# A change to a kernel

A Trainium2 kernel in Tile for eight cores. Each change is traced through the code before it is run; then its result is given, and at the end why.

## The inputs

From the reference program:

~~~python
kernel_name = 'mk_macaron_d1_jaxref_r2_cab18e'
~~~

The reference program's inputs, by name, type and shape, before any split over the cores:

~~~text
L0_attn_inp: bfloat16 [4, 2048, 512]
L0_attn_W_in: bfloat16 [512, 2048]
L0_attn_conv_w: bfloat16 [4, 1, 1024]
L0_attn_conv_b: bfloat16 [1024]
L0_attn_W_x: bfloat16 [1024, 32]
L0_attn_W_dt: bfloat16 [1024, 1024]
L0_attn_b_dt: bfloat16 [1024]
L0_attn_W_out: bfloat16 [1024, 512]
L0_attn_A: bfloat16 [1024, 16]
L0_attn_D: bfloat16 [1024]
L0_ffn_W_r: bfloat16 [512, 512]
L0_ffn_W_k: bfloat16 [512, 512]
L0_ffn_W_v: bfloat16 [512, 512]
L0_ffn_mu_r: bfloat16 [512]
L0_ffn_mu_k: bfloat16 [512]
~~~

## The kernel

This version passes the check below. Lines that stand in the diff are not repeated here, as marked.

~~~python
import numpy as np
# ... lines 2 to 8 stand in the diff
ACT = mybir.ActivationFunctionType
ALU = mybir.AluOpType
DR = bass.MemoryType.DRAM
PS = bass.MemoryType.PSUM
T = 2048
FCH = [(0, 512), (512, 512), (1024, 512), (1536, 256), (1792, 256)]
MCH = [(0, 384), (384, 512), (896, 512), (1408, 384), (1792, 256)]
NF, NM = len(FCH), len(MCH)
def y_pieces(c):
    s, n = MCH[c]
    out = []
    for f, (fs, fn) in enumerate(FCH):
        h = fn // 2
        for r in range(2):
            a, b = max(s, fs + r * h), min(s + n, fs + r * h + h)
            if a < b:
                out.append((f, r, a - s, a - fs - r * h, b - a))
    return out
NS = 16
def input_shard_spec():
    return {
        "L0_attn_inp": (("core_a", "core_b"), None, None),
        "L0_attn_conv_w": (None, None, "hbm"),
        "L0_attn_conv_b": ("hbm",),
        "L0_attn_W_dt": (None, "hbm"),
        "L0_attn_b_dt": ("hbm",),
        "L0_attn_A": ("hbm", None),
        "L0_attn_D": ("hbm",),
    }
def kernel(tc, ins, outs):
    K(tc, ins, outs).run()
class K:
    def __init__(self, tc, ins, outs):
        self.tc, self.nc, self.ins, self.out = tc, tc.nc, ins, outs[0]
    def run(self):
        tc, nc = self.tc, self.nc
        from contextlib import ExitStack
        with ExitStack() as st:
            pool = lambda name, bufs, **k: st.enter_context(tc.tile_pool(name=name, bufs=bufs, **k))
            self.cst = pool("cst", 1)
            self.w = pool("work", 2)
            self.dram = pool("dram", 1, space=DR)
            self.pm = {"A": pool("pmA", 2, space=PS), "B": pool("pmB", 2, space=PS)}
            self.pb = pool("pb", 3, space=PS)
            self.py = pool("py", 1, space=PS)
            self.pid = nc.sync.partition_id()
            self.r = self.pid % 2
            d = self.dram
            self.xh_d = [d.tile([128, 4, FCH[f][1]], BF16, name=f"xh{f}") for f in range(NF)]
            self.u_d = [d.tile([2, 128, 4 * n], BF16, name=f"ud{c}") for c, (s, n) in enumerate(MCH)]
            self.y_d = [d.tile([2, 128, 4, n // 2], BF16, name=f"yd{f}") for f, (s, n) in enumerate(FCH)]
            self.h_d = [d.tile([128, 4], BF16, name=f"hd{c}") for c in range(NF)]
            self.o_d = [d.tile([8, 128, (n // 256) * 512], BF16, name=f"od{c}") for c, (s, n) in enumerate(FCH)]
            self.res_d = [d.tile([n // 2, 512], F32, name=f"res{f}") for f, (s, n) in enumerate(FCH)]
            self.ct_d = [d.tile([NS, n], BF16, name=f"ctd{c}") for c, (s, n) in enumerate(MCH)]
            shared = [t[:] for t in self.xh_d + self.u_d + self.y_d + self.h_d + self.o_d]
            nsem = NF + NM + NM + NF + NF
            with tc.collective(replica_groups=[list(range(8))], shared_outs=shared, sems=nsem) as cc:
                self.cc = cc
                sems = list(cc.sems)
                take = lambda k: [sems.pop(0) for _ in range(k)]
# ... lines 70 to 92 stand in the diff
        for it in items[:self.LB]:
            self.bv(it)
        for k, it in enumerate(items):
            if k + self.LA < len(items):
                self.exp(items[k + self.LA])
            if k + self.LB < len(items):
                self.bv(items[k + self.LB])
            self.item(it)
            self.acc += (MCH[it[0]][1] + 50) / 562
            while self.acc >= 1:
# ... lines 103 to 108 stand in the diff
    def tick(self):
        self.now += 1
        due = [e for e in self.events if e[0] <= self.now]
# ... lines 112 to 130 stand in the diff
            n += 1
            self.tick()
        if n:
            print("chunk", c, "late by", n)
    def pair_send(self, sem, make):
        tc, cc = self.tc, self.cc
        for arm in tc.SwitchCoreId([mybir.EngineType.Pool], n=128):
            me = arm.pa.phys
            rank = arm.logical % 2
            tr = []
            for dst_rank in range(2):
                sds = make(rank, dst_rank)
                pa = PhysicalAddress.from_phys((me & ~1) | ((me & 1) ^ rank ^ dst_rank))
                for i, sd in enumerate(sds):
                    e = 8 // len(sds)
                    tr.append(remote_transfer(
                        dst_ids=[DstId(rid=pa.rid, pnc=pa.pnc)],
                        dma_engine_mask=((1 << e) - 1) << (8 * dst_rank + e * i),
                        remote_sem=(sem[dst_rank] if isinstance(sem, tuple) else sem).sem,
                        src=sd[0], dst=sd[1]))
# ... lines 151 to 209 stand in the diff
            nc.tensor.transpose(ps[:, k * H:(k + 1) * H], hxn[0:H, k * 128:(k + 1) * 128], self.idb[0:H, 0:H])
# ... lines 211 to 216 stand in the diff
            nc.sync.dma_start(t[:], src)
            return t
        Win = ins["L0_attn_W_in"]
        self.wx_in = mat(c.tile([128, 4, 512], BF16, name="winx"), Win[:, bass.ds(r * 512, 512)].rearrange("(k p) m -> p k m", p=128))
        self.wz_in = mat(c.tile([128, 4, 512], BF16, name="winz"), Win[:, bass.ds(r * 512 + 1024, 512)].rearrange("(k p) m -> p k m", p=128))
# ... lines 222 to 227 stand in the diff
        nc.vector.tensor_copy(self.A[:], ab[:])
        self.bdt = vec("L0_attn_b_dt", 4)
        self.cb = vec("L0_attn_conv_b", 4)
        Df = vec("L0_attn_D", 4)
        cwb = c.tile([128, 4, 4], BF16, name="cwb")
        for j in range(4):
            nc.sync.dma_start(cwb[:, j, :], ins["L0_attn_conv_w"][j, 0, :].rearrange("(k p) -> p k", p=128))
        cw = c.tile([128, 4, 4], F32, name="cw")
        nc.vector.tensor_copy(cw[:], cwb[:])
        self.cdiag = c.tile([128, 4, 4, 128], BF16, name="cdiag")
        self.ddiag = c.tile([128, 4, 128], BF16, name="ddiag")
        for ct in range(4):
            for j in range(4):
                nc.vector.tensor_scalar(self.cdiag[:, ct, j, :], self.idb[:], cw[:, j, ct:ct + 1], None, ALU.mult)
            yield 1
            nc.vector.tensor_scalar(self.ddiag[:, ct, :], self.idb[:], Df[:, ct:ct + 1], None, ALU.mult)
        yield 1
        self.carry = c.tile([128, 4, NS], F32, name="carry")
        nc.vector.memset(self.carry[:], 0.0)
        self.xhalo = c.tile([128, 4, 4], BF16, name="xhalo")
        self.zero4 = c.tile([128, 4], BF16, name="zero4")
        nc.vector.memset(self.zero4[:], 0.0)
    def ln_stats(self, xs, p=128):
        nc, w = self.nc, self.w
        k = len(xs)
        mv = w.tile([128, 2, 2], F32, tag="mv", name="mv")
        for i, x in enumerate(xs):
            bs = w.tile([128, 6], F32, tag="bs", name="bs")
            nc.vector.bn_stats(bs[0:p, :], x)
            nc.vector.bn_aggr(mv[0:p, i, :], bs[0:p, :])
        nm = w.tile([128, 4], F32, tag="nm", name="nm")
        nc.vector.tensor_scalar(nm[0:p, 0:k], mv[0:p, 0:k, 1], 1e-5, None, ALU.add)
        nc.vector.tensor_scalar(nm[0:p, 2:2 + k], mv[0:p, 0:k, 0], -1.0, None, ALU.mult)
        rs = w.tile([128, 4], F32, tag="rs", name="rs", bufs=4)
        nc.gpsimd.tensor_tensor(rs[0:p, 0:k], nm[0:p, 0:k], self.mh[0:p, 0:k], ALU.pow)
        nc.gpsimd.tensor_tensor(rs[0:p, 2:2 + k], nm[0:p, 2:2 + k], rs[0:p, 0:k], ALU.mult)
        return rs
    def ln_apply(self, x, rs, i, p=128):
        o = self.w.tile([128, 512], BF16, tag="lno", name="lno", bufs=2)
        self.nc.scalar.activation(o[0:p, :], x, ACT.Identity, bias=rs[0:p, 2 + i:3 + i], scale=rs[0:p, i:i + 1])
        return o
    def mm(self, Q, dt=F32):
        return self.pm[Q].tile([128, 512], dt, tag="mm", name="mm" + Q)
    def transpose_to(self, Q, dst3, src):
        nc = self.nc
# ... lines 273 to 318 stand in the diff
        x = self.w.tile([128, 2, 512], BF16, tag="f1x", name="f1x", bufs=1)
        inp = self.ins["L0_attn_inp"]
        self.nc.sync.dma_start(x[:, 0:h // 128, :], inp[0, bass.ds(self.r * h + fs, h), :].rearrange("(i p) d -> p i d", p=128))
        return x
    def F1(self, f, Q):
        nc, w = self.nc, self.w
        h = FCH[f][1] // 2
        nt = h // 128
        if f == 0:
            x = self.x0
        else:
            x = self.f1_load(f)
# ... lines 331 to 337 stand in the diff
            nc.gpsimd.tensor_tensor(x1s[i][:], x1s[i][:], x[:, i, :], ALU.add)
# ... lines 339 to 353 stand in the diff
        self.fin_x.add(f)
        yield 1
    def load_xh(self, dst, lo, hi):
        for f, (fs, fn) in enumerate(FCH):
            a, b = max(lo, fs), min(hi, fs + fn)
            if a < b:
                self.nc.sync.dma_start(dst[:, :, a - lo:b - lo], self.xh_d[f][:, :, a - fs:b - fs])
    def M(self, c, Q):
        nc, w = self.nc, self.w
        s, n = MCH[c]
        nb = n // 128
        first, last = c == 0, c == NM - 1
        lo, hi = (0 if first else s + 2), min(T, s + n + 2)
        nn = hi - lo
        off = lo - s
        while c >= 2 and c - 2 not in self.fin_y:
            yield 1
        while not all(f in self.fin_x for f, (fs, fn) in enumerate(FCH) if fs < hi):
# ... lines 372 to 457 stand in the diff
            cb = w.tile([128, 4, 512], BF16, tag="Cb", name="Cb", bufs=6)
            nc.sync.dma_start(cb[:, :, 0:n], self.ct_d[c][4 * g:4 * g + 4, :].unsqueeze(0).to_broadcast([128, 4, n]))
            Cb.append(cb)
        self.st[c] = dict(u=u, z=z, delta=delta, vT=vT, dB=dB, Cb=Cb)
        yield 1
    def exp(self, it):
        c, ct, si = it
        self.need(c)
        n = MCH[c][1]
        S = self.st[c]
        a = self.w.tile([128, 512], F32, tag="a", name="a", bufs=5)
        self.nc.scalar.activation(a[:, 0:n], S["delta"][:, ct, 0:n], ACT.Exp, scale=self.A[:, ct, si:si + 1])
        S["a", ct, si] = a
    def bv(self, it):
        c, ct, si = it
        S = self.st[c]
        b = self.pb.tile([128, 512], F32, tag="b", name="b")
        for tb in range(MCH[c][1] // 128):
            self.nc.tensor.matmul(b[:, tb * 128:(tb + 1) * 128], S["vT"][ct][:, tb * 128:(tb + 1) * 128], S["dB"][tb][:, si, :], start=True, stop=True)
        S["b", ct, si] = b
    def item(self, it):
        c, ct, si = it
        nc, w = self.nc, self.w
        n = MCH[c][1]
        S = self.st[c]
        g, q = si // 4, si % 4
        if q == 0:
            S["h4"] = w.tile([128, 4, 512], BF16, tag="h4", name="h4", bufs=4)
        h4 = S["h4"]
        init = 0.0 if c == 0 else self.carry[:, ct, si:si + 1]
        nc.vector.tensor_tensor_scan(h4[:, q, 0:n], S.pop(("a", ct, si))[:, 0:n], S.pop(("b", ct, si))[:, 0:n], init, ALU.mult, ALU.add)
        if q < 3:
            return
        if c < NM - 1:
            nc.gpsimd.tensor_copy(self.carry[:, ct, 4 * g:4 * g + 4], h4[:, :, n - 1])
        nc.gpsimd.tensor_tensor(h4[:, :, 0:n], h4[:, :, 0:n], S["Cb"][g][:, :, 0:n], ALU.mult)
        self.at(self.LY, lambda: self.ysum(c, ct, g, h4))
    def ysum(self, c, ct, g, h4):
        nc = self.nc
        n = MCH[c][1]
        S = self.st[c]
        if g == 0:
            S["y"] = self.py.tile([128, 512], F32, tag="y", name="yps")
        y = S["y"]
        for q in range(4):
            nc.tensor.matmul(y[:, 0:n], self.idb[:], h4[:, q, 0:n], start=(g == 0 and q == 0), stop=False)
# ... lines 504 to 510 stand in the diff
        z = self.st[c]["z"]
# ... lines 512 to 517 stand in the diff
        self.pair_send(self.s_y[c], mk)
# ... lines 519 to 524 stand in the diff
            return [(z4[:], self.h_d[0][:])] if rank == dr == 0 else []
        self.pair_send((self.s_h[0], None), mk)
    def F2(self, f, Q):
        nc, w = self.nc, self.w
        s, n = FCH[f]
        h = n // 2
        nt = h // 128
        while not all(c in self.fin_y for c in range(NM) if MCH[c][0] < s + n):
            yield 1
        yield 5
        ym = w.tile([128, 8, 256], BF16, tag="ym", name="ym", bufs=1)
        for rr in range(2):
            nc.sync.dma_start(ym[:, rr * 4:rr * 4 + 4, 0:h], self.y_d[f][rr])
# ... lines 538 to 552 stand in the diff
            if rank == dr or (rank == 1 and f == NF - 1):
                return []
# ... lines 555 to 563 stand in the diff
        def fin(i, th, ps):
            t = w.tile([128, 512], F32, tag="x1", name="x1", bufs=1)
            nc.vector.scalar_tensor_tensor(t[:], th[:], 1.0, ps[:], ALU.add, ALU.mult)
# ... lines 567 to 576 stand in the diff
~~~

## The check

Each version is built for the chip and then run in the instruction-level simulator with its race detector on. The run must end, and the outputs must be finite and agree with the reference within bounds. A version can fail by a data race, a semaphore race, a deadlock, NaN or inf, wrong values, a read of memory that it has not written, or a refusal by the build. The simulator fills memory that was never written with NaN and refuses most reads of bytes that still belong to an earlier tile. Tile gives a tile its slot at its first write; tiles of one tag take their slots in the order in which the code first writes them, while other ready work may be reordered; a deadlock over slots is found when the kernel is built.

## Change 1, to the kernel above

~~~diff
--- before.py
+++ after.py
@@ -2,7 +2,7 @@
 import concourse.bass as bass
 import concourse.tile as tile
 from concourse import mybir
-from concourse.libnrt import PhysicalAddress
+from concourse.libnrt import PhysicalAddress, get_dma_mask_from_physical, logical_to_physical_core_id
 from concourse.kernels.custom_comms.operand import DstId, remote_transfer
 F32 = mybir.dt.float32
 BF16 = mybir.dt.bfloat16
@@ -70,23 +70,29 @@
                 self.s_x, self.s_u, self.s_y, self.s_h, self.s_o = take(NF), take(NM), take(NM), take(NF), take(NF)
                 with tc.manual_schedule(engines={mybir.EngineType.Activation, mybir.EngineType.PE, mybir.EngineType.DVE, mybir.EngineType.Pool, mybir.EngineType.SP}):
                     self.body()
-    LA, LB, LY = 3, 2, 7
+    LA, LB, LY = 5, 2, 7
+    RATE = 1600
     def body(self):
         self.st, self.fin_x, self.fin_y = {}, set(), set()
         self.events, self.now, self.acc = [], 0, 0.0
-        self.consts_f()
-        self.q = {"A": [self.consts_m()], "B": [self.F1(0, "B")]}
+        self.cols = self.credit = 0
+        self.turn = 0
+        c = self.consts_f()
+        next(c)
+        self.q = {"A": [c, self.consts_m()], "B": [self.F1(0, "B")]}
         self.wait = {"A": 0, "B": 0}
         while self.q["B"]:
-            self.pump()
+            self.credit = 1 << 20
+            self.tick()
         while self.q["A"]:
-            self.pump()
+            self.credit = 1 << 20
+            self.tick()
         self.halo_send0()
         self.q = {"A": [self.M(0, "A")], "B": [self.F1(1, "B")]}
-        while self.q["A"] or self.q["B"]:
-            self.pump()
+        while self.q["A"]:
+            self.tick()
         self.q["A"] = [self.M(c, "A") for c in range(1, NM)]
-        self.q["B"] = [self.F1(f, "B") for f in range(2, NF)] + [self.F2(f, "B") for f in range(NF)]
+        self.q["B"] += [self.F1(f, "B") for f in range(2, NF)] + [self.F2(f, "B") for f in range(NF)]
         items = [(c, ct, si) for c in range(NM) for ct in range(4) for si in range(NS)]
         for it in items[:self.LA]:
             self.exp(it)
@@ -103,6 +109,7 @@
                 self.acc -= 1
                 self.tick()
         while self.q["A"] or self.q["B"] or self.events:
+            self.credit = 1 << 20
             self.tick()
     def at(self, lag, fn):
         self.events.append((self.now + lag, fn))
@@ -112,19 +119,24 @@
         self.events = [e for e in self.events if e[0] > self.now]
         for _, fn in due:
             fn()
-        self.pump()
-    def pump(self, keys="AB"):
-        for k in keys:
+        self.credit = min(self.credit + self.RATE, max(self.credit, 2 * self.RATE))
+        self.turn ^= 1
+        for k in ("AB", "BA")[self.turn]:
             self.wait[k] -= 1
-            if self.wait[k] > 0:
+            q = self.q[k]
+            if self.wait[k] > 0 or self.credit <= 0:
                 continue
-            q = self.q[k]
+            self.cols = 0
             while q:
                 try:
                     self.wait[k] = next(q[0]) or 1
                     break
                 except StopIteration:
                     q.pop(0)
+            self.credit -= self.cols
+    def mul(self, out, lhsT, rhs, n, **k):
+        self.nc.tensor.matmul(out, lhsT, rhs, **k)
+        self.cols += n
     def need(self, c):
         n = 0
         while c not in self.st:
@@ -151,59 +163,64 @@
             if tr:
                 cc.remote_dma_fused(tr)
     def consts_f(self):
-        nc, c, ins = self.nc, self.cst, self.ins
+        nc, c, ins, w = self.nc, self.cst, self.ins, self.w
         r = self.r
-        ident_np = np.eye(128, dtype=np.float32)
-        idf = self.w.tile([128, 128], F32, tag="x1", name="idf", bufs=1)
-        nc.sync.dma_start(idf[:], nc.inline_tensor(ident_np, name="ident_f")[:])
+        self.x0 = self.f1_load(0)
+        wn = {}
+        for nm in ("r", "k", "v"):
+            wn[nm] = w.tile([128, 4, 512], BF16, tag="h4", name="wnat", bufs=4)
+            nc.sync.dma_start(wn[nm][:], ins["L0_ffn_W_" + nm][:, :].rearrange("(a p) c -> p a c", p=128))
+        idf = w.tile([128, 128], F32, tag="x1", name="idf", bufs=1)
+        nc.scalar.dma_start(idf[:], nc.inline_tensor(np.eye(128, dtype=np.float32), name="ident_f")[:])
+        def vec(name, k, dt=F32, eng=nc.sync):
+            t = c.tile([128, k], BF16, name=name + "_b")
+            eng.dma_start(t[:], ins[name][:].rearrange("(k p) -> p k", p=128))
+            t2 = c.tile([128, k], F32, name=name + "_f")
+            nc.vector.tensor_copy(t2[:], t[:])
+            return t2
+        self.vec = vec
+        H = 8
+        hx = w.tile([H, 512], BF16, tag="lno", name="hx", bufs=2)
+        nc.vector.memset(hx[:], 0.0)
+        self.mh = c.tile([128, 4], F32, name="mh")
+        nc.vector.memset(self.mh[:], -0.5)
+        inp = ins["L0_attn_inp"]
+        for f, (fs, fn) in enumerate(FCH):
+            h = fn // 2
+            row = r * (h - 1) if f == 0 else r * h + (fs - 1)
+            nc.sync.dma_start(hx[f:f + 1, :], inp[0, bass.ds(row, 1), :])
         self.idb = c.tile([128, 128], BF16, name="idb")
         nc.vector.tensor_copy(self.idb[:], idf[:])
         rm = c.tile([128, 1], F32, name="rmask")
         rtab = nc.inline_tensor(np.repeat(np.arange(8) % 2, 128).astype(np.float32).reshape(8, 128, 1), name="rtab")
         nc.sync.dma_start(rm[:], rtab[bass.ds(self.pid, 1), :, :].rearrange("a p f -> (a p) f"))
         self.rmask = rm
-        self.mh = c.tile([128, 4], F32, name="mh")
-        nc.vector.memset(self.mh[:], -0.5)
-        self.x0 = self.f1_load(0)
-        def vec(name, k, dt=F32):
-            t = c.tile([128, k], BF16, name=name + "_b")
-            nc.sync.dma_start(t[:], ins[name][:].rearrange("(k p) -> p k", p=128))
-            if dt is BF16:
-                return t
-            t2 = c.tile([128, k], F32, name=name + "_f")
-            nc.vector.tensor_copy(t2[:], t[:])
-            return t2
-        self.vec = vec
-        mu = {"r": vec("L0_ffn_mu_r", 4), "k": vec("L0_ffn_mu_k", 4)}
+        mu = {"r": vec("L0_ffn_mu_r", 4, eng=nc.scalar), "k": vec("L0_ffn_mu_k", 4, eng=nc.scalar)}
         self.fw = {}
-        for nm in ("r", "k", "v"):
-            wn = self.w.tile([128, 4, 512], BF16, tag="ua", name="wnat", bufs=1)
-            nc.sync.dma_start(wn[:], ins["L0_ffn_W_" + nm][:, :].rearrange("(a p) c -> p a c", p=128))
+        def prep(nm):
             if nm == "v":
                 wt = c.tile([128, 4, 512], BF16, name="wvT")
+                self.fw[nm] = wt
             else:
                 w1 = c.tile([128, 4, 512], BF16, name=f"w{nm}1")
                 w2 = c.tile([128, 4, 512], BF16, name=f"w{nm}2")
+                self.fw[nm] = (w1, w2)
                 om = c.tile([128, 4], F32, name=f"om{nm}")
                 nc.vector.tensor_scalar(om[:], mu[nm][:], -1.0, 1.0, ALU.mult, ALU.add)
             for k in range(4):
-                ps = self.pm["AB"[k % 2]].tile([128, 512], BF16, tag="mm", name="psT")
+                ps = self.pm["A"].tile([128, 512], BF16, tag="mm", name="psT") if k % 2 else self.pb.tile([128, 512], BF16, tag="b", name="psT")
                 for a in range(4):
-                    nc.tensor.transpose(ps[:, a * 128:(a + 1) * 128], wn[:, a, k * 128:(k + 1) * 128], self.idb[:])
+                    nc.tensor.transpose(ps[:, a * 128:(a + 1) * 128], wn[nm][:, a, k * 128:(k + 1) * 128], self.idb[:])
                 if nm == "v":
-                    nc.vector.tensor_scalar(wt[:, k, :], ps[:], 0.25, None, ALU.mult)
+                    if k % 2:
+                        nc.vector.tensor_scalar(wt[:, k, :], ps[:], 0.25, None, ALU.mult)
+                    else:
+                        nc.scalar.activation(wt[:, k, :], ps[:], ACT.Copy, scale=0.25)
                 else:
                     nc.vector.tensor_scalar(w1[:, k, :], ps[:], mu[nm][:, k:k + 1], None, ALU.mult)
                     nc.scalar.activation(w2[:, k, :], ps[:], ACT.Identity, scale=om[:, k:k + 1])
-            self.fw[nm] = wt if nm == "v" else (w1, w2)
-        H = 8
-        hx = self.w.tile([H, 512], BF16, tag="lno", name="hx")
-        nc.vector.memset(hx[:], 0.0)
-        inp = ins["L0_attn_inp"]
-        for f, (fs, fn) in enumerate(FCH):
-            h = fn // 2
-            row = r * (h - 1) if f == 0 else r * h + (fs - 1)
-            nc.sync.dma_start(hx[f:f + 1, :], inp[0, bass.ds(row, 1), :])
+        self.rs0 = self.ln_stats([self.x0[:, i, :] for i in range(FCH[0][1] // 256)])
+        prep("r")
         hxn = self.ln_apply(hx[:], self.ln_stats([hx[:]], H), 0, H)
         ps = self.pm["A"].tile([128, 512], BF16, tag="mm", name="psT")
         for k in range(4):
@@ -211,6 +228,12 @@
         self.f1halo = c.tile([128, 4, H], BF16, name="f1halo")
         nc.vector.tensor_copy(self.f1halo[:].rearrange("p k f -> p (k f)"), ps[:, 0:4 * H])
         nc.vector.tensor_scalar(self.f1halo[:, :, 0], self.f1halo[:, :, 0], self.rmask[:], None, ALU.mult)
+        yield 1
+        yield 2
+        prep("k")
+        yield 2
+        prep("v")
+        yield 1
     def consts_m(self):
         nc, c, ins, r, vec = self.nc, self.cst, self.ins, self.r, self.vec
         def mat(t, src):
@@ -222,6 +245,7 @@
         self.wdt = mat(c.tile([128, 8, 512], BF16, name="wdt"), ins["L0_attn_W_dt"][:, :].rearrange("(k p) m -> p k m", p=128))
         self.wxp = mat(c.tile([128, 8, 32], BF16, name="wxp"), ins["L0_attn_W_x"][:, :].rearrange("(k p) m -> p k m", p=128))
         self.wout = mat(c.tile([128, 8, 512], BF16, name="wout"), ins["L0_attn_W_out"][:, :].rearrange("(k p) m -> p k m", p=128))
+        yield 1
         ab = mat(c.tile([128, 4, NS], BF16, name="Ab"), ins["L0_attn_A"][:, :].rearrange("(k p) s -> p k s", p=128))
         yield 1
         self.A = c.tile([128, 4, NS], F32, name="Af")
@@ -273,46 +297,59 @@
         ps = self.mm(Q, BF16)
         for k in range(4):
             nc.tensor.transpose(ps[:, k * 128:(k + 1) * 128], src[:, k * 128:(k + 1) * 128], self.idb[:])
-        nc.scalar.activation(dst3, ps[:].rearrange("p (k t) -> p k t", k=4), ACT.Copy)
-    def norm_T(self, Q, xs, dst):
-        rs = self.ln_stats(xs)
-        yield 6
+        self.cols += 512
+        self.at(1, lambda: nc.scalar.activation(dst3, ps[:].rearrange("p (k t) -> p k t", k=4), ACT.Copy))
+    def norm_T(self, Q, xs, dst, rs=None, post=None):
+        if rs is None:
+            rs = self.ln_stats(xs)
+            yield 7
         for i, x in enumerate(xs):
             o = self.ln_apply(x, rs, i)
-            yield 1
+            yield 2
             self.transpose_to(Q, dst(i), o)
-            yield 1
+            if post:
+                post(i, o)
+            yield 1
+        yield 1
     def ffn(self, Q, xT, h, fin):
         nc, w = self.nc, self.w
         nt = h // 128
         wr1, wr2 = self.fw["r"]
+        ths = []
+        def tanh(th, ps):
+            self.at(1, lambda: nc.scalar.activation(th[:], ps[:], ACT.Tanh, scale=0.5))
+        for i in range(nt):
+            ps = self.mm(Q)
+            for k in range(4):
+                self.mul(ps[:], xT[:, k, 1 + 128 * i:129 + 128 * i], wr1[:, k, :], 512, start=(k == 0), stop=False)
+                self.mul(ps[:], xT[:, k, 128 * i:128 + 128 * i], wr2[:, k, :], 512, start=False, stop=(k == 3))
+                if k == 1:
+                    yield 1
+            th = w.tile([128, 512], BF16, tag="th", name="th", bufs=2)
+            tanh(th, ps)
+            ths.append(th)
+            yield 1
+        ka = w.tile([128, 4, 256], BF16, tag="ka", name="ka", bufs=1)
         wk1, wk2 = self.fw["k"]
-        ths = []
-        for i in range(nt):
-            ps = self.mm(Q)
-            for k in range(4):
-                nc.tensor.matmul(ps[:], xT[:, k, 1 + 128 * i:129 + 128 * i], wr1[:, k, :], start=(k == 0), stop=False)
-                nc.tensor.matmul(ps[:], xT[:, k, 128 * i:128 + 128 * i], wr2[:, k, :], start=False, stop=(k == 3))
-            th = w.tile([128, 512], BF16, tag="th", name="th", bufs=2)
-            nc.scalar.activation(th[:], ps[:], ACT.Tanh, scale=0.5)
-            ths.append(th)
-            yield 1
-        ka = w.tile([128, 4, 256], BF16, tag="ka", name="ka", bufs=1)
-        for m in range(4):
-            ps = self.mm(Q)
-            for k in range(4):
-                nc.tensor.matmul(ps[:, 0:h], wk1[:, k, m * 128:(m + 1) * 128], xT[:, k, 1:1 + h], start=(k == 0), stop=False)
-                nc.tensor.matmul(ps[:, 0:h], wk2[:, k, m * 128:(m + 1) * 128], xT[:, k, 0:h], start=False, stop=(k == 3))
+        def relu2(m, ps):
             kr = w.tile([128, 256], BF16, tag="kr", name="kr", bufs=1)
             nc.scalar.activation(kr[:, 0:h], ps[:, 0:h], ACT.Relu)
             nc.scalar.activation(ka[:, m, 0:h], kr[:, 0:h], ACT.Square)
-            yield 1
+        for m in range(4):
+            ps = self.mm(Q)
+            for k in range(4):
+                self.mul(ps[:, 0:h], wk1[:, k, m * 128:(m + 1) * 128], xT[:, k, 1:1 + h], h, start=(k == 0), stop=False)
+                self.mul(ps[:, 0:h], wk2[:, k, m * 128:(m + 1) * 128], xT[:, k, 0:h], h, start=False, stop=(k == 3))
+            self.at(1, lambda m=m, ps=ps: relu2(m, ps))
+            yield 1
+        yield 1
         for i in range(nt):
             ps = self.mm(Q)
             for m in range(4):
-                nc.tensor.matmul(ps[:], ka[:, m, 128 * i:128 * i + 128], self.fw["v"][:, m, :], start=(m == 0), stop=(m == 3))
-            fin(i, ths[i], ps)
-            yield 1
+                self.mul(ps[:], ka[:, m, 128 * i:128 * i + 128], self.fw["v"][:, m, :], 512, start=(m == 0), stop=(m == 3))
+            self.at(2, lambda i=i, ps=ps: fin(i, ths[i], ps))
+            yield 1
+        yield 2
     def f1_load(self, f):
         fs, fn = FCH[f]
         h = fn // 2
@@ -331,7 +368,7 @@
             yield 4
         xT = w.tile([128, 4, 257], BF16, tag="xT", name="xT", bufs=1)
         nc.vector.tensor_copy(xT[:, :, 0], self.f1halo[:, :, f])
-        yield from self.norm_T(Q, [x[:, i, :] for i in range(nt)], lambda i: xT[:, :, 1 + 128 * i:129 + 128 * i])
+        yield from self.norm_T(Q, [x[:, i, :] for i in range(nt)], lambda i: xT[:, :, 1 + 128 * i:129 + 128 * i], rs=self.rs0 if f == 0 else None)
         x1s = [w.tile([128, 512], F32, tag="x3", name="x1", bufs=2) for i in range(nt)]
         def fin(i, th, ps):
             nc.vector.scalar_tensor_tensor(x1s[i][:], th[:], 1.0, ps[:], ALU.add, ALU.mult)
@@ -339,15 +376,11 @@
         yield from self.ffn(Q, xT, h, fin)
         yield 4
         x2T = w.tile([128, 4, h], BF16, tag=f"x2T{h}", name="x2T", bufs=1)
-        rs = self.ln_stats([x[:] for x in x1s])
-        yield 6
-        for i in range(nt):
-            o = self.ln_apply(x1s[i][:], rs, i)
-            yield 1
-            self.transpose_to(Q, x2T[:, :, 128 * i:128 * i + 128], o)
+        def post(i, o):
             nc.gpsimd.tensor_tensor(x1s[i][:], x1s[i][:], o[:], ALU.add)
             nc.sync.dma_start(self.res_d[f][128 * i:128 * i + 128, :], x1s[i][:])
-            yield 1
+        yield from self.norm_T(Q, [x[:] for x in x1s], lambda i: x2T[:, :, 128 * i:128 * i + 128], post=post)
+        yield 1
         xh = self.xh_d[f]
         self.pair_send(self.s_x[f], lambda rank, dr: [(x2T[:], xh[:, :, rank * h:rank * h + h])])
         self.cc.wait_inc(self.s_x[f], 16, acquire=[xh[:]])
@@ -372,86 +405,110 @@
             yield 1
         if c > 0:
             yield 4
-        xm = w.tile([128, 4, 516], BF16, tag="xm", name="xm", bufs=1)
+        xm = w.tile([128, 4, 516], BF16, tag="ua", name="xm", bufs=1)
         self.load_xh(xm, s, hi)
-        yield 4
+        yield 5
         base = 1 if first else 3
         xss = []
+        def evx(ct, xs, ps):
+            nc.scalar.activation(xs[:, base:base + nn], ps[:, 0:nn], ACT.Copy)
+        def halo(ct, xs):
+            if not last:
+                nc.vector.tensor_copy(self.xhalo[:, ct, 0:3], xs[:, n:n + 3])
         for ct in range(4):
             xs = w.tile([128, 516], BF16, tag="xs", name="xs", bufs=4)
             if first:
                 nc.vector.memset(xs[:, 0:1], 0.0)
             else:
                 nc.vector.tensor_copy(xs[:, 0:3], self.xhalo[:, ct, 0:3])
-            ps = self.mm(Q)
-            for k in range(4):
-                nc.tensor.matmul(ps[:, 0:nn], self.wx_in[:, k, ct * 128:(ct + 1) * 128], xm[:, k, off:off + nn], start=(k == 0), stop=(k == 3))
-            nc.scalar.activation(xs[:, base:base + nn], ps[:, 0:nn], ACT.Copy)
             if last:
                 nc.vector.memset(xs[:, base + nn:base + nn + 2], 0.0)
-            else:
-                nc.vector.tensor_copy(self.xhalo[:, ct, 0:3], xs[:, n:n + 3])
+            ps = self.mm(Q)
+            for k in range(4):
+                self.mul(ps[:, 0:nn], self.wx_in[:, k, ct * 128:(ct + 1) * 128], xm[:, k, off:off + nn], nn, start=(k == 0), stop=(k == 3))
+            self.at(1, lambda ct=ct, xs=xs, ps=ps: evx(ct, xs, ps))
+            self.at(4, lambda ct=ct, xs=xs: halo(ct, xs))
             xss.append(xs)
             yield 1
         z = w.tile([128, 4, 512], BF16, tag="z", name="z")
+        u = w.tile([128, 4, 512], BF16, tag="u", name="u")
         for ct in range(4):
             ps = self.mm(Q)
+            for j in range(4):
+                self.mul(ps[:, 0:n], self.cdiag[:, ct, j, :], xss[ct][:, j:j + n], n, start=(j == 0), stop=(j == 3))
+            self.at(1, lambda ct=ct, ps=ps: nc.scalar.activation(u[:, ct, 0:n], ps[:, 0:n], ACT.Identity, bias=self.cb[:, ct:ct + 1]))
+            yield 1
+        for ct in range(4):
+            ps = self.mm(Q)
             for k in range(4):
-                nc.tensor.matmul(ps[:, 0:n], self.wz_in[:, k, ct * 128:(ct + 1) * 128], xm[:, k, 0:n], start=(k == 0), stop=(k == 3))
-            nc.scalar.activation(z[:, ct, 0:n], ps[:, 0:n], ACT.Copy)
-            yield 1
-        u = w.tile([128, 4, n], BF16, tag="u", name="u")
-        for ct in range(4):
-            ps = self.mm(Q)
-            for j in range(4):
-                nc.tensor.matmul(ps[:, 0:n], self.cdiag[:, ct, j, :], xss[ct][:, j:j + n], start=(j == 0), stop=(j == 3))
-            nc.scalar.activation(u[:, ct, 0:n], ps[:, 0:n], ACT.Silu, bias=self.cb[:, ct:ct + 1])
+                self.mul(ps[:, 0:n], self.wz_in[:, k, ct * 128:(ct + 1) * 128], xm[:, k, 0:n], n, start=(k == 0), stop=(k == 3))
+            self.at(1, lambda ct=ct, ps=ps: nc.scalar.activation(z[:, ct, 0:n], ps[:, 0:n], ACT.Copy))
+            yield 1
+        yield 1
+        nc.scalar.activation(u[:, :, 0:n], u[:, :, 0:n], ACT.Silu)
         nc.scalar.activation(z[:, :, 0:n], z[:, :, 0:n], ACT.Silu)
         ud = self.u_d[c]
-        self.pair_send(self.s_u[c], lambda rank, dr: [(u[:].rearrange("p k t -> p (k t)"), ud[rank])])
+        yield 1
+        self.pair_send(self.s_u[c], lambda rank, dr: [(u[:, k, 0:n], ud[rank, :, k * n:(k + 1) * n]) for k in range(4)])
         self.cc.wait_inc(self.s_u[c], 16, acquire=[ud[:]])
+        yield 5
         ua = w.tile([128, 8, 512], BF16, tag="ua", name="ua", bufs=1)
         for rr in range(2):
             nc.sync.dma_start(ua[:, rr * 4:rr * 4 + 4, 0:n], ud[rr].rearrange("p (k t) -> p k t", k=4))
-        yield 9
+        yield 5
         ps = self.mm(Q)
         for k in range(8):
-            nc.tensor.matmul(ps[0:2 * NS, 0:n], self.wxp[:, k, :], ua[:, k, 0:n], start=(k == 0), stop=(k == 7))
+            self.mul(ps[0:2 * NS, 0:n], self.wxp[:, k, :], ua[:, k, 0:n], n, start=(k == 0), stop=(k == 7))
+            if k == 3:
+                yield 1
         bc = w.tile([2 * NS, 512], BF16, tag="bc", name="bc", bufs=1)
+        yield 1
         nc.scalar.activation(bc[:, 0:n], ps[0:2 * NS, 0:n], ACT.Copy)
-        nc.sync.dma_start(self.ct_d[c][:], bc[NS:2 * NS, 0:n])
-        yield 2
-        ps = self.mm(Q, BF16)
-        for tb in range(nb):
-            nc.tensor.transpose(ps[:, tb * NS:(tb + 1) * NS], bc[0:NS, tb * 128:(tb + 1) * 128], self.idb[0:NS, 0:NS])
         bt = w.tile([128, 4, NS], F32, tag="bt", name="bt")
-        nc.scalar.activation(bt[:, 0:nb, :], ps[:, 0:nb * NS].rearrange("p (b s) -> p b s", s=NS), ACT.Copy)
-        yield 1
         delta = w.tile([128, 4, 512], BF16, tag="delta", name="delta")
         dB = []
+        def btr():
+            nc.sync.dma_start(self.ct_d[c][:], bc[NS:2 * NS, 0:n])
+            ps = self.mm(Q, BF16)
+            for tb in range(nb):
+                nc.tensor.transpose(ps[:, tb * NS:(tb + 1) * NS], bc[0:NS, tb * 128:(tb + 1) * 128], self.idb[0:NS, 0:NS])
+            self.at(1, lambda: nc.scalar.activation(bt[:, 0:nb, :], ps[:, 0:nb * NS].rearrange("p (b s) -> p b s", s=NS), ACT.Copy))
+        def diag(tb):
+            db = w.tile([128, NS, 128], BF16, tag="dB", name="dB", bufs=8)
+            nc.gpsimd.affine_select(out=db[:], in_=bt[:, tb, :].unsqueeze(2).to_broadcast([128, NS, 128]), pattern=[[0, NS], [1, 128]],
+                                    base=0, channel_multiplier=-1, compare_op=ALU.is_equal, fill=0.0)
+            dB.append(db)
+        for tb in range(nb):
+            self.at(7 + 4 * tb, lambda tb=tb: diag(tb))
         for ct in range(4):
             ps = self.mm(Q)
             for k in range(8):
-                nc.tensor.matmul(ps[:, 0:n], self.wdt[:, k, ct * 128:(ct + 1) * 128], ua[:, k, 0:n], start=(k == 0), stop=(k == 7))
-            nc.scalar.activation(delta[:, ct, 0:n], ps[:, 0:n], ACT.Identity, bias=self.bdt[:, ct:ct + 1])
-            if ct < nb:
-                db = w.tile([128, NS, 128], BF16, tag="dB", name="dB", bufs=8)
-                nc.gpsimd.affine_select(out=db[:], in_=bt[:, ct, :].unsqueeze(2).to_broadcast([128, NS, 128]), pattern=[[0, NS], [1, 128]],
-                                        base=0, channel_multiplier=-1, compare_op=ALU.is_equal, fill=0.0)
-                dB.append(db)
-            yield 2
+                self.mul(ps[:, 0:n], self.wdt[:, k, ct * 128:(ct + 1) * 128], ua[:, k, 0:n], n, start=(k == 0), stop=(k == 7))
+                if k == 3:
+                    yield 1
+            self.at(1, lambda ct=ct, ps=ps: nc.scalar.activation(delta[:, ct, 0:n], ps[:, 0:n], ACT.Identity, bias=self.bdt[:, ct:ct + 1]))
+            yield 1
+            if ct == 1:
+                btr()
+                yield 1
+        yield 1
         nc.scalar.activation(delta[:, :, 0:n], delta[:, :, 0:n], ACT.Softplus)
-        yield 1
+        yield 5
         vT = []
-        for ct in range(4):
-            v = w.tile([128, 512], BF16, tag="v", name="v", bufs=1)
-            nc.vector.tensor_tensor(v[:, 0:n], delta[:, ct, 0:n], u[:, ct, 0:n], ALU.mult)
+        def tr(ct, v):
             ps = self.mm(Q, BF16)
             for tb in range(nb):
                 nc.tensor.transpose(ps[:, tb * 128:(tb + 1) * 128], v[:, tb * 128:(tb + 1) * 128], self.idb[:])
             vt = w.tile([128, 512], BF16, tag="vT", name="vT", bufs=6)
-            nc.scalar.activation(vt[:, 0:n], ps[:, 0:n], ACT.Copy)
+            self.at(1, lambda: nc.scalar.activation(vt[:, 0:n], ps[:, 0:n], ACT.Copy))
             vT.append(vt)
+        for ct in range(4):
+            v = w.tile([128, 512], BF16, tag="v", name="v", bufs=1)
+            nc.vector.tensor_tensor(v[:, 0:n], delta[:, ct, 0:n], u[:, ct, 0:n], ALU.mult)
+            self.at(1, lambda ct=ct, v=v: tr(ct, v))
+            yield 2
+        yield 2
+        while len(dB) < nb:
             yield 1
         Cb = []
         for g in range(4):
@@ -504,7 +561,7 @@
         if g < 3:
             return
         nc.tensor.matmul(y[:, 0:n], self.ddiag[:, ct, :], S["u"][:, ct, 0:n], start=False, stop=True)
-        self.at(1, lambda: self.gate(c, ct, y))
+        self.at(2, lambda: self.gate(c, ct, y))
     def gate(self, c, ct, y):
         nc = self.nc
         n = MCH[c][1]
@@ -512,6 +569,8 @@
         nc.vector.tensor_tensor(z[:, ct, 0:n], y[:, 0:n], z[:, ct, 0:n], ALU.mult)
         if ct < 3:
             return
+        self.at(2, lambda: self.ysend(c, z))
+    def ysend(self, c, z):
         pcs = y_pieces(c)
         def mk(rank, dr):
             return [(z[:, k, a0:a0 + ln], self.y_d[f][rank, :, k, o:o + ln]) for (f, rk, a0, o, ln) in pcs if rk == dr for k in range(4)]
@@ -519,6 +578,19 @@
         self.cc.wait_inc(self.s_y[c], 16, acquire=[self.y_d[f][:] for f in sorted({p[0] for p in pcs})])
         self.fin_y.add(c)
         del self.st[c]
+    def gather(self, sem, od, src):
+        tc, cc = self.tc, self.cc
+        for arm in tc.SwitchCoreId([mybir.EngineType.Pool], n=128):
+            node = arm.pa.node_id
+            base = arm.logical - arm.logical % 8
+            phys = lambda r: logical_to_physical_core_id(base + r, node)
+            mask = lambda r: 0x00FF if r == 0 else get_dma_mask_from_physical(phys(r), phys(0))
+            rank = arm.logical % 8
+            pa = PhysicalAddress.from_phys(phys(0), node_id=node)
+            cc.remote_dma_fused([remote_transfer(dst_ids=[DstId(rid=pa.rid, pnc=pa.pnc)], dma_engine_mask=mask(rank),
+                                                 remote_sem=sem.sem, src=src, dst=od[rank])])
+            if rank == 0:
+                cc.wait_inc(sem, sum(mask(r).bit_count() for r in range(8)), acquire=[od[:]])
     def halo_send0(self):
         z4 = self.zero4
         def mk(rank, dr):
@@ -538,15 +610,19 @@
         x3s = [w.tile([128, 512], F32, tag="x3", name="x3", bufs=2) for i in range(nt)]
         for i in range(nt):
             nc.sync.dma_start(x3s[i][:], self.res_d[f][128 * i:128 * i + 128, :])
-        yield 6
+        yield 5
         xT = w.tile([128, 4, 257], BF16, tag="xT", name="xT", bufs=1)
         for i in range(nt):
             ps = self.mm(Q)
             for k in range(8):
-                nc.tensor.matmul(ps[:], ym[:, k, 128 * i:128 * i + 128], self.wout[:, k, :], start=(k == 0), stop=(k == 7))
-            nc.vector.tensor_tensor(x3s[i][:], x3s[i][:], ps[:], ALU.add)
-            yield 1
+                self.mul(ps[:], ym[:, k, 128 * i:128 * i + 128], self.wout[:, k, :], 512, start=(k == 0), stop=(k == 7))
+                if k == 3:
+                    yield 1
+            self.at(2, lambda i=i, ps=ps: nc.vector.tensor_tensor(x3s[i][:], x3s[i][:], ps[:], ALU.add))
+            yield 1
+        yield 2
         yield from self.norm_T(Q, [x[:] for x in x3s], lambda i: xT[:, :, 1 + 128 * i:129 + 128 * i])
+        yield 2
         hl = w.tile([128, 4], BF16, tag="hl", name="hl")
         nc.vector.tensor_copy(hl[:], xT[:, :, h])
         def mk(rank, dr):
@@ -555,9 +631,10 @@
             return [(hl[:], self.h_d[f if rank == 0 else f + 1][:])]
         self.pair_send((self.s_h[f + 1] if f + 1 < NF else None, self.s_h[f]), mk)
         self.cc.wait_inc(self.s_h[f], 8, acquire=[self.h_d[f][:]])
+        yield 5
         hin = w.tile([128, 4], BF16, tag="hin", name="hin")
         nc.sync.dma_start(hin[:], self.h_d[f][:])
-        yield 7
+        yield 4
         nc.vector.tensor_copy(xT[:, :, 0], hin[:])
         yield 1
         ob = w.tile([128, 2, 512], BF16, tag="ob", name="ob", bufs=1)
@@ -567,10 +644,12 @@
             nc.gpsimd.tensor_tensor(ob[:, i, :], t[:], x3s[i][:], ALU.add)
         yield from self.ffn(Q, xT, h, fin)
         od = self.o_d[f]
-        inc = self.cc.remote_dma_broadcast_einops(od[:], ob[:, 0:nt, :].rearrange("p i d -> p (i d)"), remote_sem=self.s_o[f], repeat="R p f -> S R p f")
-        self.cc.wait_inc(self.s_o[f], inc, acquire=[od[:]])
-        for b in range(4):
-            for rr in range(2):
-                nc.sync.dma_start(self.out[b, s + rr * h:s + rr * h + h, :].rearrange("(i p) d -> p i d", p=128),
-                                  od[2 * b + rr].rearrange("p (i d) -> p i d", d=512))
-        yield 1
+        self.gather(self.s_o[f], od, ob[:, 0:nt, :].rearrange("p i d -> p (i d)"))
+        def store():
+          with self.tc.If(self.pid == 0):
+            for b in range(4):
+                for rr in range(2):
+                    nc.sync.dma_start(self.out[b, s + rr * h:s + rr * h + h, :].rearrange("(i p) d -> p i d", p=128),
+                                      od[2 * b + rr].rearrange("p (i d) -> p i d", d=512))
+        self.at(25 if f < NF - 2 else 30, store)
+        yield 1
~~~

### Trace

1. The diff, hunk by hunk.
- Imports: two core-id helpers.
- `LA` 3→5, `RATE`; `body` now starts `consts_f` as a generator, and M(0) no longer drains queue B (`+=`).
- `tick`: a column credit gates both generators; `mul` counts columns.
- `consts_f`: `wnat` moves from tag `ua` to `h4`, `psT` partly to `pb`; `mh`, `x0`, `rs0` come earlier; prep k and v sit after yields.
- `consts_m`: one yield.
- `transpose_to`, `norm_T`, `ffn`: evacuations become events.
- `F1`: uses `rs0` and `post`.
- `M`: `xm` takes tag `ua`; conv precedes z; Silu runs in place on `u`; four sends per peer; `diag` is timed at 7+4·tb.
- `gate` goes to lag 2, `ysend` to a further 2.
- `gather` to core 0 replaces the broadcast; `store` stands under `If(pid == 0)`.
- F2: yields and deferred adds.

2. `LA` against tag `a`, `bufs=5`. At k=0, exps 0..4 fill five slots and `exp(items[5])` wants a sixth. Does this lock? Its slot is released by scan 0, written later in `item(it)`. Between the two stands only `bv(2)`, on PE. Scan 0 needs a0, b0, an h4 slot and earlier DVE work, none issued after exp 5. Thus ACT waits for DVE and DVE does not wait for ACT. For general k the scan's predecessors are all earlier in the code, so induction holds. The wait costs time but makes no cycle.

3. `pb`: before item k, tiles k, k+1 and k+2 live, three of three slots. The `psT` tiles in `pb` are read by DVE or ACT inside `prep`, long before the items. PSUM totals 2+2+3+1 = 8 banks, unchanged.

4. The credit. Is a generator delayed while events still fire on time? This matters for `diag`, which reads `bt` at a fixed tick. The const loops set `credit = 1 << 20` = 1048576. Then `min(credit + 1600, max(credit, 3200))` gives credit itself while it is above 3200, so it only falls by `cols`. Counted columns: M takes about 16+16+16+8+32 = 88 per token, about 180 thousand over 2048. F1 and F2 add about 11 and 15 thousand for each of 8 row tiles, some 210 thousand. The sum is near 400 thousand, so credit never reaches 0 and no generator is skipped.

5. `diag` by ticks, t0 being the tick that schedules it. ct=0 halves at t0 and t0+1; ct=1 at t0+2 and t0+3; `btr()` at t0+4; the `bt` copy at t0+5; diag(0) at t0+7, the later ones at t0+11 and on. `bt` is written first. With nb=4 diag(3) comes at t0+19, and `while len(dB) < nb` covers publication. `bc` is evacuated before `btr` sends its upper rows to `ct_d`, and the Cb loads follow far later.

6. Deferred evacuations. In `tick` due events run before the generators, so an `at(1)` copy precedes a generator resumed by `yield 1`. Conv ct=3 reads xs 3 three ticks after conv ct=0 starts, later than its `evx`. The Silu on u and z comes after another yield. `norm_T` ends with two yields, so xT and x2T are complete for `ffn` and `pair_send`. `fin` has lag 2 and `ffn` ends three ticks on. F2's add has lag 2 against yields of 1+2. Loop values are bound by defaults or local to a call.

7. Edges of xs. M(0): nn=386, base 1, columns 1..386, column 0 zeroed; the conv reads to 387 exclusive and `halo` reads 384..386. M(4): nn=254 fills 3..256, the memset 257..258, the reads end at 259 exclusive. Every column has a writer. `halo` at lag 4 follows the read of `xhalo` in the same M.

8. Tag `ua`, one slot: xm, then ua, then the next xm. The z matmuls, last readers of xm, stand before the ua load, and the wdt matmuls before the next xm. `h4`: three `wnat` tiles of the same size are read by `prep` before any item.

9. Constants. `next(c)` ends after `prep("r")` and f1halo. prep k runs about tick 3 and prep v about tick 5; F1(0) asks for `fw["k"]` near tick 11 or later. `mh` is memset ahead of both `ln_stats`. `rs0` has four slots behind it.

10. Rings across chunks. vT (6) and Cb (6): M(c+1) needs the slots of Cb(c,0) and Cb(c,1), last used by items 51 and 55. M lasts about 60 ticks and `need` stops the items at k=59, after both. vT(c,0) and vT(c,1) end sooner. `h4` in the 256 chunk: 13 items give 13·306/562 = 7.08 ticks, so ysum comes before item 4(g+4). u, z and delta have two slots, and M(c) waits for `fin_y` of c-2.

11. `py`, one slot, with `gate` now at lag 2. In the 256 chunk four items make 2.18 ticks, so the next ysum can fire in the gate's tick and ahead of it in the list. PE then waits for the gate on DVE. The gate needs the earlier ddiag matmul and earlier DVE work, whose PE sources were issued in earlier ticks. No return path exists, so this wait ends.

12. Semaphores. s_u: four pieces of two engines make 8 per sender, 16 from two; the Trainium skill's DMA page says only a full count means the data landed, and the wait is 16. s_o: core 0 waits for the sum of all senders' mask bits, and eight slices `od[rank]` fill od. Only core 0 reads od, and the acquire names it. Whether the check looks at other cores' `out`, and how `If` takes a value from `nc.sync`, the printed lines do not show.

13. Weighing. No printed line gives a cycle, an unwritten read or a miscount. The riskiest new access is `diag` reading `bt`, closed by `btr` at t0+4 with credit far above zero; next come the sixth `a` tile and the `If` store. The forecast is a pass, with doubt on the last two.

Verdict before the run: it passes the check (chance of passing: 66 in 100).

### Result

The version passed the check.

## Why change 1 passed

A near version produced NaN or inf:

~~~text
concourse.bass_interp.WorkerFailure: Worker process crashed during simulation: 5 (exit code 1), 6 (exit code 1)
Worker 5 raised bass_rust.NonfiniteError: od0_136 has 131072 nan elements, 100%
(The other workers' errors are in this exception's `raised`, and on stderr.)
~~~

From that version to this one:

~~~diff
--- before.py
+++ after.py
@@ -647,4 +647,5 @@
         self.gather(self.s_o[f], od, ob[:, 0:nt, :].rearrange("p i d -> p (i d)"))
         def store():
+          with self.tc.If(self.pid == 0):
             for b in range(4):
                 for rr in range(2):
~~~

The place most easily broken is the final output. `gather` gives every sender one target, `pa = PhysicalAddress.from_phys(phys(0), node_id=node)`, and announces the count only under `if rank == 0`. So `od` receives its eight slices on core 0 alone; on the other cores no printed line writes it.

The line that keeps this right is `with self.tc.If(self.pid == 0):` in `store`. On core 0 the reads of `od[2 * b + rr]` wait through `acquire=[od[:]]` for the summed mask bits, and eight slices fill the tile.

The near version lacks only that `If`. All cores then run the eight stores, and workers 5 and 6 crash; the one error printed, worker 5's, is `od0_136 has 131072 nan elements, 100%`. For chunk 0, `od` is [8, 128, 1024], so 131072 = 128 × 1024 is one slice, wholly unwritten; likely the read of `od[0]` in the first store. No wait could help there: a read after the join waits for the largest count of the arms, and the join pads the other arms up to it, so the stores go ahead although no data was sent to those cores.

The deciding rule is in the code: one destination, one reader. The NaN comes from the check's fill of unwritten memory. The old kernel needed no guard, because `remote_dma_broadcast_einops` pushed `od` to every core. What the near version would do on a chip was not run.

The trace in hindsight. The forecast was right. Step 12 decided it: "Only core 0 reads od, and the acquire names it". It did not go on to say that the other cores' `od` is never written, so the `If` carries correctness; step 13 ranked `diag` reading `bt` as riskier. Recounted: 88 columns per token over 2048 tokens give 180224, 13·306/562 is 7.08, and `btr` falls at t0+4. The pass settles both doubts on `store`: the `If` on `self.pid` builds, and output stored by core 0 alone satisfies the check. Step 12 left those open as not printed. Step 10's "about 60 ticks" holds too: past its waits on `fin_y` and `fin_x`, the printed yields of `M` for c > 0 add up to 60 before `self.st[c]` is set.

To carry over. When a broadcast becomes a gather to one core, check that every later read of the destination buffer runs only on that core and behind its count.
